# Four-layer gated cross-attention network over a shared context, batched in groups

A Trainium2 kernel in Tile, and a series of changes to it. Each change is traced through the code, then its result is given.

Sixteen batch entries are handled in four groups of four, and each of the four layers runs as a pre, first, att and post part per group. In `att13` and `att2` the call `then()` starts the first part of the next group or layer inside the current one. TensorE writes all products and transposes into eight PSUM banks, split into the tags sc (3), t (2), o (1) and mm (2), while ScalarE and VectorE evacuate them and ScalarE takes the exponentials. In the third layer `keys_values` makes keys and values per batch entry, `maxima` finds each row's maximum, and `weights` puts the negated maximum into a t bank with a ones product before adding the scores and applying Exp. Tile derives all semaphores and slot waits from the order of writes and reads in the code.

## The inputs

The reference program's inputs, by name, type and shape:

~~~text
x: float32 [16, 56, 256]
ctx_1024: float32 [16, 1500, 128]
pos_1xS: int32 [1, 56]
mask_BxS2_bk0: bool [16, 1500]
mask_BxS_ik0: int32 [16, 56]
L0_xattn_W_mem: float32 [256, 128]
L0_xattn_W_gate: float32 [256, 512]
L0_xattn_b_gate: float32 [256]
L0_xattn_norm_w: float32 [256]
L1_xattn_ln_q_g: float32 [256]
L1_xattn_ln_q_b: float32 [256]
L1_xattn_Wq: float32 [256, 1024]
L1_xattn_Wkv: float32 [128, 2048]
L1_xattn_Wo: float32 [1024, 256]
L1_xattn_attn_gate: float32 [1]
L1_xattn_ln_ff_g: float32 [256]
L1_xattn_ln_ff_b: float32 [256]
L1_xattn_W1: float32 [256, 1024]
L1_xattn_W2: float32 [1024, 256]
L1_xattn_ff_gate: float32 [1]
L2_xattn_ln_in_w: float32 [256]
L2_xattn_ln_post_attn_w: float32 [256]
L2_xattn_ln_post_cross_w: float32 [256]
L2_xattn_v_qkv: float32 [256, 768]
L2_xattn_l_qkv: float32 [256, 768]
L2_xattn_v_dense: float32 [256, 256]
L2_xattn_l_dense: float32 [256, 256]
L2_xattn_cq_w: float32 [256, 128]
L2_xattn_ckv_w: float32 [128, 256]
L2_xattn_cdense_w: float32 [128, 256]
L2_xattn_v_gate: float32 [256, 688]
L2_xattn_v_up: float32 [256, 688]
L2_xattn_v_down: float32 [688, 256]
L2_xattn_l_gate: float32 [256, 688]
L2_xattn_l_up: float32 [256, 688]
L2_xattn_l_down: float32 [688, 256]
L3_xattn_ln_q_g: float32 [256]
L3_xattn_ln_q_b: float32 [256]
L3_xattn_Wq: float32 [256, 1024]
L3_xattn_Wkv: float32 [128, 2048]
L3_xattn_Wo: float32 [1024, 256]
L3_xattn_attn_gate: float32 [1]
L3_xattn_ln_ff_g: float32 [256]
L3_xattn_ln_ff_b: float32 [256]
L3_xattn_W1: float32 [256, 1024]
L3_xattn_W2: float32 [1024, 256]
L3_xattn_ff_gate: float32 [1]
~~~

## The kernel

This version passes the check below. Parts that the changes do not touch are left out, as marked.

~~~python
from contextlib import ExitStack
from functools import partial
import concourse.bass as bass
import concourse.tile as tile
from concourse import mybir
from concourse.masks import make_identity
from concourse._compat import with_exitstack
F32 = mybir.dt.float32
F32R = mybir.dt.float32r
BF16 = mybir.dt.bfloat16
I32 = mybir.dt.int32
U32 = mybir.dt.uint32
U8 = mybir.dt.uint8
AF = mybir.ActivationFunctionType
ALU = mybir.AluOpType
AX = mybir.AxisListType
PSUM = bass.MemoryType.PSUM
B, N, M = 16, 56, 1500
D, DM = 256, 128
G = 4
NG = B // G
T = G * N
NT = G // 2
TP = 2 * N
NC, CP = 12, 125
NS, SW = 3, 500
VW = 33
KV = NC * 4 * VW + 32
H = 16
R = H * N
FFI = 1024
I2 = 688
NF2 = 6
BIG = 1.0e30
LOWEST = -3.0e38
VEC = {
# ... lines 37 to 45 left out
GATE = {"L1_attn": 0, "L1_ff": 1, "L3_attn": 2, "L3_ff": 3}
@with_exitstack
def tile_kernel(ctx: ExitStack, tc: tile.TileContext, a, layers=4, groups=NG):
    nc = tc.nc
    const = ctx.enter_context(tc.tile_pool(name="const", bufs=1))
    wpool = ctx.enter_context(tc.tile_pool(name="w", bufs=3))
    kpool = ctx.enter_context(tc.tile_pool(name="ctxp", bufs=2))
    mpool = ctx.enter_context(tc.tile_pool(name="mask", bufs=2))
    big = ctx.enter_context(tc.tile_pool(name="big", bufs=2))
    ppool = ctx.enter_context(tc.tile_pool(name="pp", bufs=6))
    ptpool = ctx.enter_context(tc.tile_pool(name="ptp", bufs=4))
    xpool = ctx.enter_context(tc.tile_pool(name="xp", bufs=2))
    tpool = ctx.enter_context(tc.tile_pool(name="tp", bufs=5))
    small = ctx.enter_context(tc.tile_pool(name="small", bufs=12))
    ps_s = ctx.enter_context(tc.tile_pool(name="ps_s", bufs=3, space=PSUM))
    ps_t = ctx.enter_context(tc.tile_pool(name="ps_t", bufs=2, space=PSUM))
    ps_o = ctx.enter_context(tc.tile_pool(name="ps_o", bufs=1, space=PSUM))
    ps_m = ctx.enter_context(tc.tile_pool(name="ps_m", bufs=2, space=PSUM))
    def psum(pool, tag):
        return pool.tile([128, 512], F32, tag=tag, name=tag)
    def mm():
        return psum(ps_m, "mm")
    def turn():
        return psum(ps_t, "t")
    def stat(w):
        return small.tile([128, w], F32, tag="stat", name="stat", padded_shape=[128, 16])
    def few(w):
        return small.tile([128, w], F32, tag="few", name="few", padded_shape=[128, 8])
    def tmp(name):
        return tpool.tile([128, 512], F32, tag="tmp", name=name)
    def load_kt(b):
        kt = kpool.tile([DM, M], F32, tag="kt", name="kt")
        nc.sync.dma_start(kt, a["ctxT"][b])
        return kt
    def load_kv(b):
        kv = kpool.tile([CP, KV], F32, tag="kv", name="kv")[:, : NC * DM].rearrange(
            "p (c d) -> p c d", c=NC
        )
        nc.sync.dma_start(kv, a["ctx"][b])
        return kv
    def load_ctx(b):
        return load_kt(b), load_kv(b)
    def load_mask(b):
        m32 = mpool.tile([128, M // 4], U32, tag="m32", bufs=1, name="m32")
        nc.sync.dma_start(m32, a["mask_k"][b : b + 1, :].to_broadcast([128, M // 4]))
        mb = mpool.tile([128, M], BF16, tag="mb", name="mb")
        nc.gpsimd.tensor_scalar(mb, m32.bitcast(U8), BIG, -BIG, ALU.mult, ALU.add)
        return mb
    def load_w(*parts, tag="w", bufs=None):
        w = wpool.tile([128, 2048], F32, tag=tag, bufs=bufs, name=tag)
        got, at = [], 0
        for src, c, f in parts:
            view = w[:, at : at + c * f].rearrange("p (c f) -> p c f", c=c)
            rows = src.shape[0]
            full = rows // 128
            nc.sync.dma_start(
                view[:, :full, :], src[: full * 128, :].rearrange("(c p) f -> p c f", p=128)
            )
            if rows % 128:
                nc.sync.dma_start(view[: rows % 128, full, :], src[full * 128 :, :])
            got.append(view)
            at += c * f
        return got
    xs = [const.tile([TP, NT, D], F32, name=f"x{gi}") for gi in range(groups)]
    def load_x(gi):
        nc.sync.dma_start(
            xs[gi], a["x"][gi * T : (gi + 1) * T, :].rearrange("(i p) d -> p i d", p=TP)
        )
    ident = const.tile([128, 128], F32, name="ident")
    make_identity(nc, ident)
    sizes = {"hm": 18, "m_pair": 2 * 64, "causal": N, "vecs": 22, "gates": 4, "rope": 33}
    tables = const.tile([128, sum(sizes.values())], F32, name="tables")
# ... lines 118 to 125 left out
    l2w = const.tile([128, 768], F32, name="l2w")
    ck, cv = l2w[:, :DM], l2w[:, DM : 2 * DM]
    cd = l2w[:, 2 * DM :].rearrange("p (g d) -> p g d", g=2)
    nml = const.tile([TP, 128], F32, name="nml")
    ones = const.tile([128, 1], F32, name="ones")
    eps5 = const.tile([128, 1], F32, name="eps5")
    eps6 = const.tile([128, 1], F32, name="eps6")
    nc.vector.memset(eps5, 1e-5)
    nc.vector.memset(eps6, 1e-6)
    vm = const.tile([128, B, N], BF16, name="vm")
    nvm = const.tile([128, B, N], BF16, name="nvm")
    rope = const.tile([TP, 32], F32, name="rope")
    def fill_constants():
# ... lines 139 to 144 left out
        tt = ppool.tile([128, M], I32, tag="p", name="tt")
        nc.sync.dma_start(tt[:, : B * N], a["token_types"].to_broadcast([128, B * N]))
        is1 = ppool.tile([128, M], F32, tag="p", name="is1")
# ... lines 148 to 152 left out
        room = ppool.tile([128, M], F32, tag="p", name="room")[:N]
# ... lines 154 to 168 left out
    def scalar_copy(out, in_, scale=1.0):
        nc.scalar.activation(out, in_, AF.Copy, scale=scale)
    def to_T(xn):
        p = mm()
        for c in range(2):
            for i in range(NT):
                nc.tensor.transpose(
                    p[:, c * T + i * TP : c * T + (i + 1) * TP],
                    xn[:, i, c * 128 : (c + 1) * 128],
                    ident[:TP, :TP],
                )
        return p[:, : 2 * T].rearrange("p (c t) -> p c t", c=2)
    def layernorm_T(x, g, b):
# ... lines 182 to 191 left out
        xn = xpool.tile([TP, NT, D], F32, tag="xn", name="xn")
# ... lines 193 to 198 left out
        xT = xpool.tile([128, 2, T], F32, tag="xT", bufs=5, name="xT")
# ... lines 200 to 206 left out
    def rms_rstd(x):
        ss = stat(NT)[:TP]
        sq = xpool.tile([TP, NT, D], F32, tag="xn", name="sq")
        for i in range(NT):
            nc.scalar.activation(sq[:, i, :], x[:, i, :], AF.Square, accum_out=ss[:, i : i + 1])
        rstd = stat(NT)[:TP]
        nc.scalar.activation(rstd, ss, AF.Sqrt, bias=eps6[:TP], scale=1.0 / D)
        nc.vector.reciprocal(rstd, rstd)
        return rstd
    def rmsnorm_T(x, w, gi, masked):
        rstd = rms_rstd(x)
        xn = xpool.tile([TP, NT, D], F32, tag="xn", name="xn")
# ... lines 219 to 224 left out
        if not masked:
            xT = xpool.tile([128, 2, T], F32, tag="xT", bufs=5, name="xT")
# ... lines 227 to 232 left out
        for m in (vm, nvm):
            xT = xpool.tile([128, 2, T], F32, tag="xT", bufs=5, name="xT")
# ... lines 235 to 242 left out
    def attend(qa, rows, kt, kv, mask, ot):
        for g0 in range(0, rows, 256):
            gw = min(256, rows - g0)
            ps = []
            for off in range(g0, g0 + gw, 128):
                n = min(128, g0 + gw - off)
                p = ppool.tile([128, M], F32, tag="p", name="p")
# ... lines 250 to 275 left out
            for c0 in range(0, NC, step):
# ... lines 277 to 285 left out
                pt = ptpool.tile([CP, 512], F32, tag="pt", name="pt")
# ... lines 287 to 297 left out
    def long_tile(name):
        return big.tile([128, 1920], F32, tag="qT", name=name)
    memory_w, halves_of, queries = [], {}, {}
    def pre0(gi):
        x = xs[gi]
        load_x(gi)
        if not gi:
            w = wpool.tile([128, 2048], F32, tag="w", name="w")
# ... lines 306 to 321 left out
    def load_pair(n):
        kvs = []
        for b in (2 * n, 2 * n + 1):
            if n % 3:
                kv = big.tile([128, 2 * R], F32, tag=("ot", "hT")[n % 3 - 1], name="kv_")
                kv = kv[:CP, : NC * DM].rearrange("p (c d) -> p c d", c=NC)
                nc.sync.dma_start(kv, a["ctx"][b])
            else:
                kv = load_kv(b)
            kvs.append(kv)
        halves_of[n] = kvs
    def turn_pair(n):
        kts = [
            kpool.tile([DM, M], F32, tag="kt", name="kt"),
            big.tile([128, 2 * R], F32, tag="qa", name="kt_")[:, :M],
        ]
        kvs = halves_of[n]
        for s in range(NS):
            for i in range(2):
                t = turn()
                for j in range(4):
                    last = nc.tensor.transpose(
                        t[:, j * CP : (j + 1) * CP], kvs[i][:, 4 * s + j, :], ident[:CP, :CP]
                    )
                dst = kts[i][:, s * SW : (s + 1) * SW]
                if (i + s) % 2:
                    nc.vector.tensor_copy(dst, t[:, :SW])
                else:
                    scalar_copy(dst, t[:, :SW])
        halves_of[n] = kts, kvs, last.ins.name
    def first0(gi, state):
        if not gi:
            load_pair(1)
            w = memory_w[0]
            nc.sync.dma_start(w[:, 256:1536], a["L0_w"][:, 256:])
            nc.sync.dma_start(w[:, 1536:1792], a["b_gate"].to_broadcast([128, D]))
            nc.sync.dma_start(w[:, 1792:], a["norm_w"].to_broadcast([128, D]))
            turn_pair(0)
            scores_pair(0)
    def scores_pair(n):
        kts, kvs, turned_at = halves_of[n]
        qT = queries[n * 2 // G]
        b0 = n * 2 % G
        p = ppool.tile([128, M], F32, tag="p", name="p")
        mx = few(NS)
        for s in range(NS):
            sc = psum(ps_s, "sc")
            cols = slice(s * SW, (s + 1) * SW)
            for i in range(2):
                product = nc.tensor.matmul(
                    sc[i * 64 : (i + 1) * 64, :SW], qT[:, b0 + i, :], kts[i][:, cols],
                    start=True, stop=True,
                )
                tc.add_manual_dep(
# ... lines 376 to 378 left out
                    ),
                    reason="products in halves stand together",
                )
            nc.vector.tensor_scalar(
                p[:, cols], sc[:, :SW], 1.0, LOWEST, ALU.mult, ALU.max,
                accum_out=mx[:, s : s + 1],
            )
        nm = few(1)
        nc.vector.tensor_reduce(nm, mx[:, :NS], AX.X, ALU.max, negate=True)
        den = few(1)
        nc.scalar.activation(p, p, AF.Exp, bias=nm, accum_out=den)
        nc.vector.reciprocal(den, den)
        halves_of[n] = kvs, p, den
    def att0(gi, state, then):
        hT, cT = state
        for b0 in range(0, G, 2):
            if b0 + 2 == G:
# ... lines 396 to 402 left out
            kvs, p, den = halves_of.pop(at)
            o = psum(ps_o, "o")
            for c0 in range(0, NC, 4):
                t = turn()
                for j in range(4):
                    nc.tensor.transpose(
                        t[:CP, j * 128 : (j + 1) * 128],
                        p[:, (c0 + j) * CP : (c0 + j + 1) * CP], ident,
                    )
                pt = ptpool.tile([CP, 512], F32, tag="pt", name="pt")
                if c0 == 0:
                    nc.vector.tensor_copy(pt, t[:CP])
                else:
                    scalar_copy(pt, t[:CP])
                for j in range(4):
                    c = c0 + j
                    for i in range(2):
                        nc.tensor.matmul(
                            o[i * 64 : (i + 1) * 64, :DM],
                            pt[:, j * 128 + i * 64 : j * 128 + (i + 1) * 64], kvs[i][:, c, :],
                            start=(c == 0), stop=(c == NC - 1), skip_group_check=True,
                        )
            on = mpool.tile([128, 2, T], F32, tag="own", bufs=1, name="on").rearrange(
                "p s t -> p (s t)"
            )[:, :DM]
            nc.vector.tensor_scalar(on, o[:, :DM], den, None, ALU.mult)
            t = turn()
            nc.tensor.transpose(t[:, :128], on, ident)
            scalar_copy(
                cT[:, b0 * N : (b0 + 2) * N].rearrange("p (i n) -> p i n", i=2),
                t[:, :128].rearrange("p (i n) -> p i n", i=2)[:, :, :N],
            )
        if not gi:
            fill_constants()
    def post0(gi, state):
        x = xs[gi]
        hT, cT = state
        w = memory_w[0]
        w_memT = w[:, 256:512]
# ... lines 442 to 444 left out
        for c in range(2):
            nc.tensor.matmul(
                mp[:, c * T : (c + 1) * T], w_memT[:, c * 128 : (c + 1) * 128], cT,
                start=True, stop=True,
            )
        mT = xpool.tile([128, 2, T], F32, tag="xT", bufs=5, name="mT")
        scalar_copy(mT, mp[:, : 2 * T].rearrange("p (c t) -> p c t", c=2))
        gp = mm()
        for i in range(NT):
            for f in range(4):
                src = hT if f < 2 else mT
                nc.tensor.matmul(
                    gp[:TP, i * D : (i + 1) * D], src[:, f % 2, i * TP : (i + 1) * TP],
                    w_gateT[:, f, :], start=(f == 0), stop=(f == 3),
                )
        gate = xpool.tile([TP, NT, D], F32, tag="xn", name="gate")
# ... lines 461 to 464 left out
        for i in range(NT):
            nc.tensor.matmul(
                np_[:TP, i * D : (i + 1) * D], cT[:, i * TP : (i + 1) * TP], w_memT,
                start=True, stop=True,
            )
        nc.vector.tensor_mul(
# ... lines 471 to 479 left out
    def pre13(name, gi):
        x = xs[gi]
        (wq,) = load_w((a[name + "_Wq"], 2, H * 64))
        xT = layernorm_T(x, name + "_ln_q_g", name + "_ln_q_b")
        qT = long_tile("qT")[:, : 8 * T].rearrange("p (j t) -> p j t", j=8)
        for j0 in range(0, 8, 2):
            p = mm()
            for j in range(2):
                for c in range(2):
                    nc.tensor.matmul(
                        p[:, j * T : (j + 1) * T],
                        wq[:, c, (j0 + j) * 128 : (j0 + j + 1) * 128], xT[:, c, :],
                        start=(c == 0), stop=(c == 1),
                    )
            scalar_copy(
                qT[:, j0 : j0 + 2, :], p[:, : 2 * T].rearrange("p (j t) -> p j t", j=2), 0.125
            )
        return {"qT": qT}
    def absorbed(name, qT, pr):
        wkT = heads_w[name][0]
        tok = slice(pr * TP, (pr + 1) * TP)
        qa = big.tile([128, 2, H, N], F32, tag="qa", name="qa")
        for j0 in range(0, 8, 4):
            halves = [turn() for _ in range(2)]
            for j in range(4):
                for e in range(2):
                    nc.tensor.matmul(
                        halves[e][:, j * TP : (j + 1) * TP],
                        wkT[e * 64 : (e + 1) * 64, j0 + j, :],
                        qT[e * 64 : (e + 1) * 64, j0 + j, tok],
                        start=True, stop=True,
                    )
            for e in range(2):
                for b in range(2):
                    src = halves[e][:, : 4 * TP].rearrange("p (j b n) -> p b j n", b=2, n=N)[:, b]
                    dst = qa[:, b].rearrange("p (j e) n -> p e j n", e=2)[:, e, j0 : j0 + 4]
                    if b:
                        nc.vector.tensor_copy(dst, src)
                    else:
                        scalar_copy(dst, src)
        return qa
    def att13(name, gi, state, then):
        qT = state["qT"]
        wv = heads_w[name][1][:, 0, :]
        oT = big.tile([128, 8, T], F32, tag="hT", bufs=2, name="oT")
        qa = state["qa"]
        for pr in range(NT):
            tok = slice(pr * TP, (pr + 1) * TP)
            ot = big.tile([128, 2, H, N], F32, tag="ot", name="ot")
            for b in range(2):
                bi = gi * G + pr * 2 + b
                if b:
                    if pr + 1 < NT:
                        after = absorbed(name, qT, pr + 1)
                    else:
                        then()
                attend(
                    qa[:, b].rearrange("p h n -> p (h n)"), R, *load_ctx(bi), load_mask(bi),
                    ot[:, b].rearrange("p h n -> p (h n)"),
                )
            for j0 in range(0, 8, 4):
                p = turn()
                for j in range(4):
                    for e in range(2):
                        h = 2 * (j0 + j) + e
                        nc.tensor.matmul(
                            p[e * 64 : (e + 1) * 64, j * TP : (j + 1) * TP],
                            wv[:, h * 64 : (h + 1) * 64], ot[:, :, h, :],
                            start=True, stop=True,
                        )
                scalar_copy(
                    oT[:, j0 : j0 + 4, tok], p[:, : 4 * TP].rearrange("p (j t) -> p j t", j=4)
                )
            qa = after
        state["oT"] = oT
    def first13(name, gi, state):
        if name not in heads_w:
            heads_w[name] = load_w(
                (a[name + "_WkT"], 8, DM), (a[name + "_Wv"], 1, H * 64), tag="wl", bufs=1
            )
        state["qa"] = absorbed(name, state["qT"], 0)
    def post13(name, gi, state):
        x = xs[gi]
        oT = state["oT"]
        gc = GATE[name + "_attn"]
        (wo,) = load_w((a[name + "_Wo"], 8, D))
        p = mm()
        for i in range(NT):
            for j in range(8):
                nc.tensor.matmul(
                    p[:TP, i * D : (i + 1) * D], oT[:, j, i * TP : (i + 1) * TP], wo[:, j, :],
                    start=(j == 0), stop=(j == 7),
                )
        xf = x.rearrange("p i d -> p (i d)")
        nc.vector.scalar_tensor_tensor(
            xf, p[:TP, : NT * D], gates[:TP, gc : gc + 1], xf, ALU.mult, ALU.add
        )
        (w1,) = load_w((a[name + "_W1"], 2, FFI))
        xT = layernorm_T(x, name + "_ln_ff_g", name + "_ln_ff_b")
        hT = big.tile([128, 8, T], F32, tag="hT", bufs=2, name="hT")
        for j0 in range(0, 8, 2):
            p = mm()
            for j in range(2):
                for c in range(2):
                    nc.tensor.matmul(
                        p[:, j * T : (j + 1) * T],
                        w1[:, c, (j0 + j) * 128 : (j0 + j + 1) * 128], xT[:, c, :],
                        start=(c == 0), stop=(c == 1),
                    )
            nc.scalar.activation(
                hT[:, j0 : j0 + 2, :], p[:, : 2 * T].rearrange("p (j t) -> p j t", j=2), AF.Gelu
            )
        (w2,) = load_w((a[name + "_W2"], 8, D))
        p = mm()
        for i in range(NT):
            for j in range(8):
                nc.tensor.matmul(
                    p[:TP, i * D : (i + 1) * D], hT[:, j, i * TP : (i + 1) * TP], w2[:, j, :],
                    start=(j == 0), stop=(j == 7),
                )
        nc.vector.scalar_tensor_tensor(
            xf, p[:TP, : NT * D], gates[:TP, gc + 1 : gc + 2], xf, ALU.mult, ALU.add
        )
    def self_attention(qT, kT, vb, b, cT):
        tok = slice(b * N, (b + 1) * N)
        sp = mm()
        for c in range(2):
            qblk = tmp("qblk")[:, : 8 * N].rearrange("p (h n) -> p h n", h=8)
            nc.vector.tensor_tensor(
                qblk, qT[:, c, tok].unsqueeze(1).to_broadcast([128, 8, N]),
                m_self.unsqueeze(2).to_broadcast([128, 8, N]), ALU.mult,
            )
            for j in range(4):
                at = (c * 4 + j) * N
                nc.tensor.matmul(
                    sp[:TP, at : at + N],
                    qblk[:, 2 * j : 2 * j + 2, :].rearrange("p h n -> p (h n)"),
                    kT[:, c, tok], start=True, stop=True,
                )
        s = tmp("s")[:TP, : 8 * N].rearrange("p (j k) -> p j k", j=8)
        nc.vector.tensor_tensor(
            s, sp[:TP, : 8 * N].rearrange("p (j k) -> p j k", j=8),
            causal.unsqueeze(1).to_broadcast([TP, 8, N]), ALU.add,
        )
        mx = stat(8)[:TP]
        nc.vector.tensor_reduce(mx, s, AX.X, ALU.max)
        nc.vector.tensor_tensor(s, s, mx.unsqueeze(2).to_broadcast([TP, 8, N]), ALU.subtract)
        nc.scalar.activation(s, s, AF.Exp)
        den = stat(8)[:TP]
        nc.vector.tensor_reduce(den, s, AX.X, ALU.add)
        nc.vector.reciprocal(den, den)
        nc.vector.tensor_tensor(s, s, den.unsqueeze(2).to_broadcast([TP, 8, N]), ALU.mult)
        for c in range(2):
            t = mm()
# ... lines 634 to 640 left out
            for j in range(4):
                nc.tensor.matmul(
                    o[j * 32 : (j + 1) * 32, :TP],
                    vb[:, c * 128 + j * 32 : c * 128 + (j + 1) * 32],
                    pt[:, j * TP : (j + 1) * TP], start=True, stop=True,
                )
            own = tmp("own")[:, :TP].rearrange("p (h n) -> p h n", h=2)
            nc.vector.tensor_tensor(
                own, o[:, :TP].rearrange("p (h n) -> p h n", h=2),
                m_two.unsqueeze(2).to_broadcast([128, 2, N]), ALU.mult,
            )
            nc.vector.tensor_add(cT[:, c, tok], own[:, 0], own[:, 1])
    def pre2(gi):
# ... lines 654 to 657 left out
        (cqw,) = load_w((a["L2_cq_w4"], 2, 4 * DM))
        xe = rmsnorm_T(x, "L2_ln_in_w", gi, True)
        experts = [(xe[0], wqv, 0), (xe[0], wqv, 1), (xe[1], wql, 0), (xe[1], wql, 1)]
        l2 = long_tile("l2")
        qkT = l2[:, : 4 * T].rearrange("p (c t) -> p c t", c=4)
        for i in range(NT):
# ... lines 664 to 673 left out
            def tabl(lo, hi):
                return rope[:, lo:hi].unsqueeze(1).to_broadcast([TP, 32, hi - lo])
            nc.vector.tensor_tensor(qk, pv, tabl(0, 16), ALU.mult)
            nc.vector.tensor_tensor(qr[:, :, 0:8], pv[:, :, 8:16], tabl(16, 24), ALU.mult)
# ... lines 678 to 699 left out
        cT = xpool.tile([128, 2, T], F32, tag="xT", bufs=5, name="cT")
# ... lines 701 to 703 left out
        for n, m in enumerate((vm, nvm)):
            mrow = m[:, gi * G : (gi + 1) * G, :].rearrange("p b n -> p (b n)")
            nc.vector.tensor_tensor(
                ce[:, n], cT, mrow.unsqueeze(1).to_broadcast([128, 2, T]), ALU.mult
            )
        p = mm()
# ... lines 710 to 716 left out
        nc.vector.tensor_add(xf, xf, p[:TP, : NT * D])
        xT = rmsnorm_T(x, "L2_ln_post_cross_w", gi, False)
        cq = l2[:, 4 * T : 8 * T].rearrange("p (g t) -> p g t", g=4)
        for g0 in range(0, 4, 2):
# ... lines 721 to 725 left out
                        xT[:, c, :], start=(c == 0), stop=(c == 1),
                    )
            pv = p[:, : 2 * T].rearrange("p (g t) -> p g t", g=2)
            dst = cq[:, g0 : g0 + 2, :]
            scalar_copy(dst.bitcast(F32R), pv, 8.0 ** -0.5)
            nc.vector.scalar_tensor_tensor(
                dst[64:].bitcast(F32R), pv[64:], 8.0 ** -0.5, dst[64:], ALU.mult, ALU.subtract
            )
        return {"cq": cq, "ccT": l2[:, : 2 * T].rearrange("p (g t) -> p g t", g=2)}
    cross = {}
    def keys_values(b, state):
        made = {}
        state["made"][b % G] = made
        kt = load_kt(b)
        kh, kl = (big.tile([128, 2 * R], F32, tag="qa", name=n)[:, :M] for n in ("kh", "kl"))
        made["k"] = kh, kl
        vc = kpool.tile([CP, KV], F32, tag="kv", name="vc")
        made["v"] = vc
        vcs = vc[:, : NC * 4 * VW].rearrange("p (c g d) -> p c g d", c=NC, g=4)
        nc.gpsimd.memset(vcs[:, :, :, 32:33], 1.0)
        nc.gpsimd.memset(vc[:, NC * 4 * VW :], 0.0)
        qs = mpool.tile([128, 4, 4, N], F32, tag="mb", name="qs")
        made["q"] = qs
        cq = state["cq"][:, :, b % G * N : (b % G + 1) * N]
        nc.gpsimd.tensor_tensor(
            qs.bitcast(F32R), cq.unsqueeze(2).to_broadcast([128, 4, 4, N]),
            m_four.unsqueeze(1).unsqueeze(3).to_broadcast([128, 4, 4, N]), ALU.mult,
        )
        for s in range(NS):
            p = turn()
            cols = slice(s * SW, (s + 1) * SW)
            nc.tensor.matmul(p[:, :SW], ck, kt[:, cols], start=True, stop=True)
            scalar_copy(kh[:, cols].bitcast(F32R), p[:, :SW])
            nc.vector.tensor_tensor(
                kl[:, cols].bitcast(F32R), p[:, :SW], kh[:, cols], ALU.subtract
            )
            yield
        for c0 in range(0, NC, 4):
            p = turn()
            for c in range(c0, c0 + 4):
                nc.tensor.matmul(
                    p[:CP, (c - c0) * DM : (c - c0 + 1) * DM], kt[:, c * CP : (c + 1) * CP],
                    cv, start=True, stop=True,
                )
            scalar_copy(
                vcs[:, c0 : c0 + 4, :, 0:32],
                p[:CP, : 4 * DM].rearrange("p (c g d) -> p c g d", c=4, g=4),
            )
            yield
    def made_of(n):
        gi, at = divmod(n, 2 * G)
        return cross[gi]["made"][at // 2]
    def ask(n):
        made = made_of(n)
        k4s = made.setdefault("k4", {})
        for g in (n % 2 * 2, n % 2 * 2 + 1):
            k4s[g] = ppool.tile([128, M], F32, tag="p", name="k4")
            for i in range(4):
                nc.sync.dma_start(
                    k4s[g][i * 32 : (i + 1) * 32], made["k"][i % 2][g * 32 : (g + 1) * 32]
                )
    def maxima(n):
        made = made_of(n)
        mx = small.tile([TP, 4, NS], F32, tag="mx", bufs=2, name="mx")
        for k in range(4):
            g, e = n % 2 * 2 + k // 2, k % 2
            q = made["q"][:, g, 2 * e : 2 * e + 2, :].rearrange("p h n -> p (h n)").bitcast(F32R)
            for s in range(NS):
                cols = slice(s * SW, (s + 1) * SW)
                sc = psum(ps_s, "sc")
                nc.tensor.matmul(
                    sc[:TP, :SW], q, made["k4"][g][:, cols].bitcast(F32R), start=True, stop=True
                )
                nc.vector.tensor_scalar(
                    sc[:TP, :SW], sc[:TP, :SW], 1.0, LOWEST, ALU.mult, ALU.max,
                    accum_out=mx[:, k, s : s + 1],
                )
                yield
        nm = few(4)[:TP]
        nc.vector.tensor_reduce(nm, mx, AX.X, ALU.max, negate=True)
        nc.vector.tensor_copy(nml[:, 0:4].bitcast(F32R), nm)
        nc.vector.tensor_tensor(nml[:, 4:8].bitcast(F32R), nm, nml[:, 0:4], ALU.subtract)
        t = turn()
        nc.tensor.transpose(t[:, :TP], nml, ident[:TP, :TP])
        if "room" not in made:
            made["room"] = big.tile([128, 2 * R], F32, tag="ot", name="cross")
        sh = made["room"][:, n % 2 * 4 * TP : (n % 2 + 1) * 4 * TP].rearrange(
            "p (k q) -> p k q", k=4
        )
        nc.vector.tensor_tensor(
            sh.bitcast(F32R), t[:, :TP].unsqueeze(1).to_broadcast([128, 4, TP]),
            m_block.unsqueeze(2).to_broadcast([128, 4, TP]), ALU.mult,
        )
        made.setdefault("sh", {})[n % 2] = sh
        yield
    def weights(n, r):
        made = made_of(n)
        sh = made["sh"][n % 2]
        pts = []
        for i in range(2):
            g = n % 2 * 2 + i
            q = made["q"][:, g].rearrange("p h n -> p (h n)").bitcast(F32R)
            t = turn()
            nc.tensor.matmul(
                t[:CP, : 2 * T].rearrange("p (j q) -> p j q", j=2),
                ones.bitcast(F32R).to_broadcast([128, CP]),
                sh[:, 2 * i : 2 * i + 2].rearrange("p e q -> p (e q)").unsqueeze(1)
                .to_broadcast([128, 2, T]).bitcast(F32R),
                start=True, stop=False, skip_group_check=True,
            )
            for j in range(2):
                c = 2 * r + j
                nc.tensor.matmul(
                    t[:CP, j * T : (j + 1) * T],
                    made["k4"][g][:, c * CP : (c + 1) * CP].bitcast(F32R), q,
                    start=False, stop=True, skip_group_check=True,
                )
            pt = ptpool.tile([CP, 512], F32, tag="pt", name="pt")
            nc.scalar.activation(pt[:, : 2 * T], t[:CP, : 2 * T], AF.Exp)
            pts.append(pt)
        return pts
    def sums(n, r, pts, o, last):
        made = made_of(n)
        half = n % 2
        for j in range(2):
            c = 2 * r + j
            for i in range(2):
                at = (c * 4 + 2 * half + i) * VW
                av = nc.tensor.matmul(
                    o[i * 64 : (i + 1) * 64, half * T : (half + 1) * T],
                    made["v"][:, at : at + 64], pts[i][:, j * T : (j + 1) * T],
                    start=(c == 0), stop=(c == NC - 1), skip_group_check=True,
                )
                if c == 0 and half:
                    tc.add_manual_dep(
                        av.ins, last[i],
                        mybir.DependencyInfo(
                            mybir.DependencyClass.NoSync, mybir.DependencyReason.DATA
                        ),
                        reason="groups of sums in a bank",
                    )
                last[i] = av.ins.name
    def cross_own(o, out):
        own = mpool.tile([128, 2 * T], F32, tag="own", bufs=1, name="own")
        scalar_copy(own, o[:, : 2 * T])
        t = turn()
        for k in range(4):
            nc.tensor.transpose(
                t[:TP, k * 128 : (k + 1) * 128], own[:, k * TP : (k + 1) * TP], ident
            )
        rden = few(8)[:TP].rearrange("p (g e i) -> p g e i", g=2, e=2)
        nc.vector.reciprocal(
            rden, t[:TP].rearrange("p (g e i d) -> p g e i d", g=2, e=2, i=2)[:, :, :, :, 32]
        )
        rd = ptpool.tile([CP, 512], F32, tag="pt", name="rd")[:TP].rearrange(
            "p (g e i d) -> p g e i d", g=2, e=2, i=2
        )
        for e in range(2):
            nc.vector.tensor_tensor(
                rd[:, :, e], m_pair[:, e].unsqueeze(1).unsqueeze(1).to_broadcast([TP, 2, 2, 64]),
                rden[:, :, e].unsqueeze(3).to_broadcast([TP, 2, 2, 64]), ALU.mult,
            )
        r = turn()
        for k in range(4):
            nc.tensor.transpose(
                r[:, k * TP : (k + 1) * TP],
                rd[:, k // 2, k % 2].rearrange("p i d -> p (i d)"), ident[:TP, :TP],
            )
        nc.vector.tensor_tensor(own, own, r[:, : 2 * T], ALU.mult)
        ownv = own.rearrange("p (g e q) -> p g e q", g=2, e=2)
        nc.vector.tensor_add(ownv[:, :, 0], ownv[:, :, 0], ownv[:, :, 1])
        nc.vector.tensor_add(out, ownv[:, :, 0, :N], ownv[:, :, 0, N:])
    def first2(gi, state):
        cross[gi] = state
        state["made"] = {}
        for _ in keys_values(gi * G, state):
            pass
    def att2(gi, state, then):
        x = xs[gi]
        xf = x.rearrange("p i d -> p (i d)")
        ccT = state["ccT"]
        start, end = gi * 2 * G, groups * 2 * G
        if not gi:
            ask(0)
            ask(1)
            for _ in maxima(0):
                pass
        ready = cross.pop("ready", None)
        for n in range(start, start + 2 * G):
            b, half = divmod(n - start, 2)
            if not half:
                o = psum(ps_o, "o")
                last = [None, None]
                making = keys_values(gi * G + b + 1, state) if b + 1 < G else iter(())
                if b + 1 == G:
                    then()
            looking = maxima(n + 1) if n + 1 < end else iter(())
            if ready is None:
                ready = weights(n, 0)
            for r in range(NC // 2):
                pts = ready
                if r == NC // 2 - 1:
                    for _ in looking:
                        pass
                    ready = weights(n + 1, 0) if n + 1 < end else None
                else:
                    ready = weights(n, r + 1)
                if not half:
                    next(making, None)
                if r == 3 and n + 2 < end:
                    ask(n + 2)
                for _ in range(3):
                    next(looking, None)
                sums(n, r, pts, o, last)
            if half:
                cross_own(o, ccT[:, :, b * N : (b + 1) * N])
        cross["ready"] = ready
        p = turn()
        for i in range(NT):
            for g in range(2):
                nc.tensor.matmul(
                    p[:TP, i * D : (i + 1) * D], ccT[:, g, i * TP : (i + 1) * TP], cd[:, g, :],
                    start=(g == 0), stop=(g == 1),
                )
        nc.vector.tensor_add(xf, xf, p[:TP, : NT * D])
    def post2(gi, state):
        x = xs[gi]
        xf = x.rearrange("p i d -> p (i d)")
        xe = rmsnorm_T(x, "L2_ln_post_attn_w", gi, True)
        hs, downs = [], []
        for n, e in enumerate("vl"):
            (wg,) = load_w((a[f"L2_{e}_gate"], 2, I2))
            (wu,) = load_w((a[f"L2_{e}_up"], 2, I2))
            hT = big.tile([128, 8, T], F32, tag="hT", bufs=2, name="h2T")
# ... lines 960 to 985 left out
    for name in ("L1", "L3"):
        parts.append(tuple(partial(f, name) for f in (pre13, first13, att13, post13)))
    parts.insert(2, (pre2, first2, att2, post2))
    items = [(*parts[l], gi) for l in range(layers) for gi in range(groups)]
    states = {0: items[0][0](items[0][4])}
    def first(k):
        if k < len(items):
            items[k][1](items[k][4], states[k])
    first(0)
    for k in range(len(items) + 1):
# ... lines 996 to 1004 left out
        if k < len(items):
            _, _, att, _, gi = items[k]
            att(gi, states[k], partial(first, k + 1))
def constants():
    import numpy as np
# ... lines 1010 to 1026 left out
def layout(i):
# ... lines 1028 to 1030 left out
    out = {
        "x": i["x"].reshape(B * N, D),
        "ctx": c.reshape(B, NC, CP, DM).transpose(0, 2, 1, 3),
        "ctxT": c.transpose(0, 2, 1),
        "mask_k": np.ascontiguousarray(i["mask_BxS2_bk0"]).view(np.uint32),
# ... lines 1036 to 1075 left out
def kernel(**inputs):
    import concourse.bacc as _bacc
    import concourse.tile as _tile
    from concourse.bass_utils import run_bass_kernel_spmd as _run
    nc = _bacc.Bacc("TRN2", target_bir_lowering=False, num_devices=1)
    arrays, args = {}, {}
    for name, v in layout(inputs).items():
        arrays[f"in_{name}"] = v
        args[name] = nc.dram_tensor(
            f"in_{name}", v.shape, mybir.dt.from_np(v.dtype), kind="ExternalInput"
        ).ap()
    args["out"] = nc.dram_tensor("out_x", (B * N, D), F32, kind="ExternalOutput").ap()
# ... lines 1088 to 1092 left out
~~~

## The check

Each version is built for the chip and then run in the instruction-level simulator with its race detector on. The run must end, and the outputs must be finite and agree with the reference within bounds. A version can fail by a data race (a PSUM bank conflict among them), a semaphore race, a deadlock, NaN or inf, wrong values, a read of memory that it has not written, or a refusal by the build. The simulator fills memory that was never written with NaN and refuses most reads of bytes that still belong to an earlier tile. Tile gives a tile its slot at its first write; tiles of one tag take their slots in the order in which the code first writes them, while other ready work may be reordered; a deadlock over slots is found when the kernel is built.

## Change 1, to the kernel above

~~~diff
--- before.py
+++ after.py
@@ -495,12 +495,12 @@
                 qT[:, j0 : j0 + 2, :], p[:, : 2 * T].rearrange("p (j t) -> p j t", j=2), 0.125
             )
         return {"qT": qT}
-    def absorbed(name, qT, pr):
+    def absorbed(name, qT, pr, bank=turn):
         wkT = heads_w[name][0]
         tok = slice(pr * TP, (pr + 1) * TP)
         qa = big.tile([128, 2, H, N], F32, tag="qa", name="qa")
         for j0 in range(0, 8, 4):
-            halves = [turn() for _ in range(2)]
+            halves = [bank() for _ in range(2)]
             for j in range(4):
                 for e in range(2):
                     nc.tensor.matmul(
@@ -557,7 +557,7 @@
             heads_w[name] = load_w(
                 (a[name + "_WkT"], 8, DM), (a[name + "_Wv"], 1, H * 64), tag="wl", bufs=1
             )
-        state["qa"] = absorbed(name, state["qT"], 0)
+        state["qa"] = absorbed(name, state["qT"], 0, lambda: psum(ps_s, "sc"))
     def post13(name, gi, state):
         x = xs[gi]
         oT = state["oT"]
@@ -732,7 +732,7 @@
                 dst[64:].bitcast(F32R), pv[64:], 8.0 ** -0.5, dst[64:], ALU.mult, ALU.subtract
             )
         return {"cq": cq, "ccT": l2[:, : 2 * T].rearrange("p (g t) -> p g t", g=2)}
-    cross = {}
+    cross = {"begun": 0}
     def keys_values(b, state):
         made = {}
         state["made"][b % G] = made
@@ -752,7 +752,7 @@
             m_four.unsqueeze(1).unsqueeze(3).to_broadcast([128, 4, 4, N]), ALU.mult,
         )
         for s in range(NS):
-            p = turn()
+            p = psum(ps_s, "sc")
             cols = slice(s * SW, (s + 1) * SW)
             nc.tensor.matmul(p[:, :SW], ck, kt[:, cols], start=True, stop=True)
             scalar_copy(kh[:, cols].bitcast(F32R), p[:, :SW])
@@ -761,7 +761,7 @@
             )
             yield
         for c0 in range(0, NC, 4):
-            p = turn()
+            p = psum(ps_s, "sc")
             for c in range(c0, c0 + 4):
                 nc.tensor.matmul(
                     p[:CP, (c - c0) * DM : (c - c0 + 1) * DM], kt[:, c * CP : (c + 1) * CP],
@@ -805,7 +805,7 @@
         nc.vector.tensor_reduce(nm, mx, AX.X, ALU.max, negate=True)
         nc.vector.tensor_copy(nml[:, 0:4].bitcast(F32R), nm)
         nc.vector.tensor_tensor(nml[:, 4:8].bitcast(F32R), nm, nml[:, 0:4], ALU.subtract)
-        t = turn()
+        t = psum(ps_s, "sc")
         nc.tensor.transpose(t[:, :TP], nml, ident[:TP, :TP])
         if "room" not in made:
             made["room"] = big.tile([128, 2 * R], F32, tag="ot", name="cross")
@@ -817,6 +817,14 @@
             m_block.unsqueeze(2).to_broadcast([128, 4, TP]), ALU.mult,
         )
         made.setdefault("sh", {})[n % 2] = sh
+        less = made["room"][:CP, (2 + n % 2) * 4 * TP : (3 + n % 2) * 4 * TP]
+        t = psum(ps_s, "sc")
+        nc.tensor.matmul(
+            t[:CP, : 4 * TP], ones.bitcast(F32R).to_broadcast([128, CP]),
+            sh.rearrange("p k q -> p (k q)").bitcast(F32R), start=True, stop=True,
+        )
+        nc.vector.tensor_copy(less, t[:CP, : 4 * TP])
+        made.setdefault("less", {})[n % 2] = less
         yield
     def weights(n, r):
         made = made_of(n)
@@ -826,13 +834,20 @@
             g = n % 2 * 2 + i
             q = made["q"][:, g].rearrange("p h n -> p (h n)").bitcast(F32R)
             t = turn()
-            nc.tensor.matmul(
-                t[:CP, : 2 * T].rearrange("p (j q) -> p j q", j=2),
-                ones.bitcast(F32R).to_broadcast([128, CP]),
-                sh[:, 2 * i : 2 * i + 2].rearrange("p e q -> p (e q)").unsqueeze(1)
-                .to_broadcast([128, 2, T]).bitcast(F32R),
-                start=True, stop=False, skip_group_check=True,
-            )
+            both = t[:CP, : 2 * T].rearrange("p (j q) -> p j q", j=2)
+            if cross["begun"] < 2:
+                cross["begun"] += 1
+                nc.tensor.matmul(
+                    both, ones.bitcast(F32R).to_broadcast([128, CP]),
+                    sh[:, 2 * i : 2 * i + 2].rearrange("p e q -> p (e q)").unsqueeze(1)
+                    .to_broadcast([128, 2, T]).bitcast(F32R),
+                    start=True, stop=False, skip_group_check=True,
+                )
+            else:
+                scalar_copy(
+                    both, made["less"][n % 2][:, i * T : (i + 1) * T].unsqueeze(1)
+                    .to_broadcast([CP, 2, T]),
+                )
             for j in range(2):
                 c = 2 * r + j
                 nc.tensor.matmul(
@@ -868,7 +883,7 @@
     def cross_own(o, out):
         own = mpool.tile([128, 2 * T], F32, tag="own", bufs=1, name="own")
         scalar_copy(own, o[:, : 2 * T])
-        t = turn()
+        t = psum(ps_s, "sc")
         for k in range(4):
             nc.tensor.transpose(
                 t[:TP, k * 128 : (k + 1) * 128], own[:, k * TP : (k + 1) * TP], ident
@@ -885,7 +900,7 @@
                 rd[:, :, e], m_pair[:, e].unsqueeze(1).unsqueeze(1).to_broadcast([TP, 2, 2, 64]),
                 rden[:, :, e].unsqueeze(3).to_broadcast([TP, 2, 2, 64]), ALU.mult,
             )
-        r = turn()
+        r = psum(ps_s, "sc")
         for k in range(4):
             nc.tensor.transpose(
                 r[:, k * TP : (k + 1) * TP],
@@ -940,7 +955,7 @@
             if half:
                 cross_own(o, ccT[:, :, b * N : (b + 1) * N])
         cross["ready"] = ready
-        p = turn()
+        p = psum(ps_s, "sc")
         for i in range(NT):
             for g in range(2):
                 nc.tensor.matmul(
~~~

The change seeds most weights tiles with a ScalarE copy of less instead of a ones matmul, and moves several turn() tiles, including all of keys_values, to sc. Two things are to be checked: whether both t banks keep their written bits set wherever weights accumulates, and whether the sc tiles of keys_values(0) can be freed without waiting on the attend call that follows then().

The first two tiles of `weights` meet `cross["begun"] < 2` and get a ones product with `start=True` over 448 columns of 125 partitions. The second needs nothing of the first, whose bank stays held until its Exp, so both t banks are covered. In this layer only `weights` then calls `turn()`, with `start=False` products, so the bits stay set.

In `att13`, `then()` stands before the last `attend` and runs `keys_values(0)`. Tag qa has two slots: `kh` takes one, and the live `qa`, which `attend` must still read, keeps the other. `kl` waits for `attend`. Each key tile is read by `kl[:, cols].bitcast(F32R), p[:, :SW], kh[:, cols], ALU.subtract`, so three key tiles keep all three sc slots and the first value tile queues fourth.

`attend` multiplies `qa` into PSUM. It cannot use t, whose two slots the kernel above holds across this same wait; its score slices belong in sc, behind that fourth tile. `kl` waits for `qa`, `qa` for `attend`, `attend` for sc, and sc for `kl`: the circle is closed.

Verdict: it deadlocks.

Result: the version deadlocked.

~~~text
DeadlockException: Deadlock detected!
Tile wl_14948 (needed by I-14949, InstDMACopy from kernel.py::101) is waiting for a slot of tag 'wl' (without tag= or offset=, a tile's tag is its name) of pool 'w' (bufs=1); all of that tag's slots are held by wl_1186.
Tile w_7827 (needed by I-7828, InstDMACopy from kernel.py::101) is waiting for a slot of tag 'w' (without tag= or offset=, a tile's tag is its name) of pool 'w' (bufs=3); all of that tag's slots are held by w_7740, w_7760, w_7807.
Tile kt_8263 (needed by I-8264, InstDMACopy from kernel.py::78) is waiting for a slot of tag 'kt' (without tag= or offset=, a tile's tag is its name) of pool 'ctxp' (bufs=2); all of that tag's slots are held by kt_7351, kt_7390.
[cut]
~~~

## Change 2, to the kernel above

This one passes the check and is taken as given; some later changes start from it.

~~~diff
--- before.py
+++ after.py
@@ -495,12 +495,12 @@
                 qT[:, j0 : j0 + 2, :], p[:, : 2 * T].rearrange("p (j t) -> p j t", j=2), 0.125
             )
         return {"qT": qT}
-    def absorbed(name, qT, pr):
+    def absorbed(name, qT, pr, bank=turn):
         wkT = heads_w[name][0]
         tok = slice(pr * TP, (pr + 1) * TP)
         qa = big.tile([128, 2, H, N], F32, tag="qa", name="qa")
         for j0 in range(0, 8, 4):
-            halves = [turn() for _ in range(2)]
+            halves = [bank() for _ in range(2)]
             for j in range(4):
                 for e in range(2):
                     nc.tensor.matmul(
@@ -557,7 +557,7 @@
             heads_w[name] = load_w(
                 (a[name + "_WkT"], 8, DM), (a[name + "_Wv"], 1, H * 64), tag="wl", bufs=1
             )
-        state["qa"] = absorbed(name, state["qT"], 0)
+        state["qa"] = absorbed(name, state["qT"], 0, partial(psum, ps_s, "sc"))
     def post13(name, gi, state):
         x = xs[gi]
         oT = state["oT"]
@@ -732,8 +732,9 @@
                 dst[64:].bitcast(F32R), pv[64:], 8.0 ** -0.5, dst[64:], ALU.mult, ALU.subtract
             )
         return {"cq": cq, "ccT": l2[:, : 2 * T].rearrange("p (g t) -> p g t", g=2)}
-    cross = {}
+    cross = {"begun": 0}
     def keys_values(b, state):
+        bank = partial(psum, ps_s, "sc") if b else turn
         made = {}
         state["made"][b % G] = made
         kt = load_kt(b)
@@ -752,7 +753,7 @@
             m_four.unsqueeze(1).unsqueeze(3).to_broadcast([128, 4, 4, N]), ALU.mult,
         )
         for s in range(NS):
-            p = turn()
+            p = bank()
             cols = slice(s * SW, (s + 1) * SW)
             nc.tensor.matmul(p[:, :SW], ck, kt[:, cols], start=True, stop=True)
             scalar_copy(kh[:, cols].bitcast(F32R), p[:, :SW])
@@ -761,7 +762,7 @@
             )
             yield
         for c0 in range(0, NC, 4):
-            p = turn()
+            p = bank()
             for c in range(c0, c0 + 4):
                 nc.tensor.matmul(
                     p[:CP, (c - c0) * DM : (c - c0 + 1) * DM], kt[:, c * CP : (c + 1) * CP],
@@ -805,34 +806,49 @@
         nc.vector.tensor_reduce(nm, mx, AX.X, ALU.max, negate=True)
         nc.vector.tensor_copy(nml[:, 0:4].bitcast(F32R), nm)
         nc.vector.tensor_tensor(nml[:, 4:8].bitcast(F32R), nm, nml[:, 0:4], ALU.subtract)
-        t = turn()
+        t = psum(ps_s, "sc")
         nc.tensor.transpose(t[:, :TP], nml, ident[:TP, :TP])
-        if "room" not in made:
-            made["room"] = big.tile([128, 2 * R], F32, tag="ot", name="cross")
-        sh = made["room"][:, n % 2 * 4 * TP : (n % 2 + 1) * 4 * TP].rearrange(
-            "p (k q) -> p k q", k=4
-        )
+        if "room" not in cross:
+            cross["room"] = [
+                big.tile([128, 2 * R], F32, tag="ot", name=m).rearrange(
+                    "p (n k q) -> p n k q", n=4, k=4
+                )
+                for m in ("cross", "less")
+            ]
+        sh, less = (m[:, n % 4] for m in cross["room"])
         nc.vector.tensor_tensor(
             sh.bitcast(F32R), t[:, :TP].unsqueeze(1).to_broadcast([128, 4, TP]),
             m_block.unsqueeze(2).to_broadcast([128, 4, TP]), ALU.mult,
         )
-        made.setdefault("sh", {})[n % 2] = sh
+        t = psum(ps_s, "sc")
+        nc.tensor.matmul(
+            t[:CP, : 4 * TP], ones.bitcast(F32R).to_broadcast([128, CP]),
+            sh.rearrange("p k q -> p (k q)").bitcast(F32R), start=True, stop=True,
+        )
+        nc.vector.tensor_copy(less[:CP].rearrange("p k q -> p (k q)"), t[:CP, : 4 * TP])
         yield
     def weights(n, r):
         made = made_of(n)
-        sh = made["sh"][n % 2]
+        sh, less = (m[:, n % 4] for m in cross["room"])
         pts = []
         for i in range(2):
             g = n % 2 * 2 + i
             q = made["q"][:, g].rearrange("p h n -> p (h n)").bitcast(F32R)
             t = turn()
-            nc.tensor.matmul(
-                t[:CP, : 2 * T].rearrange("p (j q) -> p j q", j=2),
-                ones.bitcast(F32R).to_broadcast([128, CP]),
-                sh[:, 2 * i : 2 * i + 2].rearrange("p e q -> p (e q)").unsqueeze(1)
-                .to_broadcast([128, 2, T]).bitcast(F32R),
-                start=True, stop=False, skip_group_check=True,
-            )
+            both = t[:CP, : 2 * T].rearrange("p (j q) -> p j q", j=2)
+            if cross["begun"] < 2:
+                cross["begun"] += 1
+                nc.tensor.matmul(
+                    both, ones.bitcast(F32R).to_broadcast([128, CP]),
+                    sh[:, 2 * i : 2 * i + 2].rearrange("p e q -> p (e q)").unsqueeze(1)
+                    .to_broadcast([128, 2, T]).bitcast(F32R),
+                    start=True, stop=False, skip_group_check=True,
+                )
+            else:
+                scalar_copy(
+                    both, less[:CP, 2 * i : 2 * i + 2].rearrange("p e q -> p (e q)").unsqueeze(1)
+                    .to_broadcast([CP, 2, T]),
+                )
             for j in range(2):
                 c = 2 * r + j
                 nc.tensor.matmul(
@@ -868,7 +884,7 @@
     def cross_own(o, out):
         own = mpool.tile([128, 2 * T], F32, tag="own", bufs=1, name="own")
         scalar_copy(own, o[:, : 2 * T])
-        t = turn()
+        t = psum(ps_s, "sc")
         for k in range(4):
             nc.tensor.transpose(
                 t[:TP, k * 128 : (k + 1) * 128], own[:, k * TP : (k + 1) * TP], ident
@@ -885,7 +901,7 @@
                 rd[:, :, e], m_pair[:, e].unsqueeze(1).unsqueeze(1).to_broadcast([TP, 2, 2, 64]),
                 rden[:, :, e].unsqueeze(3).to_broadcast([TP, 2, 2, 64]), ALU.mult,
             )
-        r = turn()
+        r = psum(ps_s, "sc")
         for k in range(4):
             nc.tensor.transpose(
                 r[:, k * TP : (k + 1) * TP],
@@ -940,7 +956,7 @@
             if half:
                 cross_own(o, ccT[:, :, b * N : (b + 1) * N])
         cross["ready"] = ready
-        p = turn()
+        p = psum(ps_s, "sc")
         for i in range(NT):
             for g in range(2):
                 nc.tensor.matmul(
~~~

## Change 3, on top of change 2

~~~diff
--- before.py
+++ after.py
@@ -500,7 +500,7 @@
         tok = slice(pr * TP, (pr + 1) * TP)
         qa = big.tile([128, 2, H, N], F32, tag="qa", name="qa")
         for j0 in range(0, 8, 4):
-            halves = [bank() for _ in range(2)]
+            halves = [turn() for _ in range(2)]
             for j in range(4):
                 for e in range(2):
                     nc.tensor.matmul(
~~~

The change makes absorbed take its halves from turn() in every call, so the bank argument passed by first13 goes unused. Two things are to be checked: whether the start=True products of absorbed, when then() runs it inside att2, leave set written bits for every column later weights calls accumulate on, and whether the two halves obtain t slots without waiting on later work.

At gi = 3, `then()` in `att2` runs `first13` for L3 at n = 30, after `weights(30, 0)` and before `weights(30, 1)`. The `halves` are filled together, j by j with e inside, so both are live and take both t banks. Each has four products of 128 partitions and 112 columns, every one with `start=True`. The Trainium skill's PSUM page says such a product clears the bits of the whole bank on the quadrants it writes, then sets only its own columns. After j = 3 only columns 336 to 447 are set.

`weights(30, 1)` copies `less` into those banks and issues products with `start=False`. Columns 0 to 335 have clear bits, so the products overwrite the seed there. The Exp of `t[:CP, : 2 * T]` takes raw scores with no maximum removed, and it overflows.

The halves themselves are freed by copies into `qa`. Its slot comes from `kh` or `kl` of b = 15, last read by `ask(30)` and `ask(31)` in items 28 and 29, so no later work is awaited. The slots are sound, and the values become non-finite.

Verdict: it produces NaN or inf.

Result: the version produced NaN or inf.

~~~text
NonfiniteError: dt.float32@t_14966_set:[[512, 125], [1, 448]]_acted has 1291 nonfinite elements, 2.305357142857143%
~~~

## Change 4, to the kernel above

~~~diff
--- before.py
+++ after.py
@@ -761,7 +761,7 @@
             )
             yield
         for c0 in range(0, NC, 4):
-            p = turn()
+            p = psum(ps_s, "sc")
             for c in range(c0, c0 + 4):
                 nc.tensor.matmul(
                     p[:CP, (c - c0) * DM : (c - c0 + 1) * DM], kt[:, c * CP : (c + 1) * CP],
~~~

The change moves the value-product tiles of keys_values from turn() to the sc tag of ps_s. Two things are to be checked: whether these tiles, when then() runs keys_values(0) ahead of the last attend, release their sc slots without waiting on that attend, and whether keys_values and maxima can alternate on three sc slots with each tile read before its slot is reused.

Each of the three value tiles gets four products of `kt` with `cv`, 128 columns apart, and has one reader: `scalar_copy` into `vcs`. That copy needs a slot for `vc` and no slot of tag qa. `then()` is called before `*load_ctx(bi)` is evaluated for the last `attend`, so `vc` and `kt` come ahead of that call's `kv` and `kt` and wait only for earlier `attend` calls. The key tiles, whose subtract writes `kl`, remain in t. The value products read none of them, so the value tiles leave the sc slots without waiting on the last `attend`.

In `att2`, each trip calls `next(looking, None)` three times and, when n is even, `next(making, None)` once. A value tile is written and copied out between two yields. A tile of `maxima` is written by one product and read by one `tensor_scalar` with `accum_out=mx[:, k, s : s + 1]`, also before its yield. No sc tile is left unread across a yield, and neither reader needs a later sc tile. Tile holds each slot until its reader is done, so three slots serve both generators.

Verdict: it passes the check.

Result: the version passed the check.

## Change 5, to the kernel above

~~~diff
--- before.py
+++ after.py
@@ -885,7 +885,7 @@
                 rd[:, :, e], m_pair[:, e].unsqueeze(1).unsqueeze(1).to_broadcast([TP, 2, 2, 64]),
                 rden[:, :, e].unsqueeze(3).to_broadcast([TP, 2, 2, 64]), ALU.mult,
             )
-        r = turn()
+        r = psum(ps_s, "sc")
         for k in range(4):
             nc.tensor.transpose(
                 r[:, k * TP : (k + 1) * TP],
@@ -940,7 +940,7 @@
             if half:
                 cross_own(o, ccT[:, :, b * N : (b + 1) * N])
         cross["ready"] = ready
-        p = turn()
+        p = psum(ps_s, "sc")
         for i in range(NT):
             for g in range(2):
                 nc.tensor.matmul(
~~~

The change moves the second transpose tile r of cross_own and the final product tile p of att2 from turn() to sc. Two things are to be checked: whether r and p can obtain and release sc slots in code order alongside the tiles of maxima and attend, and whether every column read from r and p is written in that same tile first.

`r` is written by four transposes of `rd` and read by `nc.vector.tensor_tensor(own, own, r[:, : 2 * T], ALU.mult)`. `rd` comes from `rden`, which comes from the t tile of `own`, which comes from `o`; its pt slot is freed by `sums(n, 5)` or earlier calls. All of that precedes it in the code. In sc order `r` follows the tiles of `maxima(n + 1)`, which the loop over `looking` has finished, and precedes those of `maxima(n + 2)`. `p` needs `ccT` and `cd`, and `tensor_add` into `xf` frees it. The sc tiles of the next `maxima`, and any of the L3 `attend` calls, come behind it, and neither `r` nor `p` waits for them.

The transposes fill `r[:, k * TP : (k + 1) * TP]` for k 0 to 3, 128 partitions and 448 columns, exactly the `2 * T` read. The products fill `p` over 112 partitions in two runs of 256, the 512 columns read. For each i, g = 0 starts and g = 1 adds before the next i starts. The later start clears bits, not the finished data.

Verdict: it passes the check.

Result: the version passed the check.

## Change 6, on top of change 2

~~~diff
--- before.py
+++ after.py
@@ -753,7 +753,7 @@
             m_four.unsqueeze(1).unsqueeze(3).to_broadcast([128, 4, 4, N]), ALU.mult,
         )
         for s in range(NS):
-            p = bank()
+            p = turn()
             cols = slice(s * SW, (s + 1) * SW)
             nc.tensor.matmul(p[:, :SW], ck, kt[:, cols], start=True, stop=True)
             scalar_copy(kh[:, cols].bitcast(F32R), p[:, :SW])
~~~

The change takes the key-product tiles of keys_values from turn() for every b, leaving the value products on bank(). Two things are to be checked: whether a start=True key product in a t bank leaves written bits set over all partitions and columns that later weights calls accumulate on, and whether these tiles free their t slots without waiting on later t tiles.

A key tile has a single product, `nc.tensor.matmul(p[:, :SW], ck, kt[:, cols], start=True, stop=True)`. `ck` has 128 columns, so it writes 128 partitions and columns 0 to 499. By the Trainium skill's PSUM page it clears the bank's bits on all four quadrants and then sets those of its columns. No second `start=True` product follows in that tile. `weights` uses 125 partitions and columns 0 to 447, all inside the set area, so a copied seed in that bank is still added to.

The tile is read by `scalar_copy` into `kh` and by the subtract into `kl`. For b = 0 `bank` was already `turn`. For a later `b`, made in item n, the two qa slots belong to the previous pair, whose last readers are `ask(n)` and `ask(n + 1)`, called in items n - 2 and n - 1, or before the loop for n = 0. In t order the tile stands behind `weights(n, r + 1)`, or behind `weights(n, 0)` when `then()` makes it; the Exp of either needs pt slots freed by earlier `sums` calls, by the `rd` of an earlier `cross_own` or, for `weights(0, 1)`, by the products of earlier `attend` calls. Every wait points to earlier code, and the value tiles stay on `bank`.

Verdict: it passes the check.

Result: the version passed the check.
